# A change to a kernel

A Trainium2 kernel in Tile for eight cores. Each change is traced through the code before it is run; then its result is given, and at the end why.

## The inputs

From the reference program:

~~~python
kernel_name = 'mk_xattn_seq_d2_seqx_r2_f21963'
~~~

The reference program's inputs, by name, type and shape, before any split over the cores:

~~~text
x: bfloat16 [4, 1024, 512]
ctx_1024: bfloat16 [4, 1024, 512]
L0_xattn_Wq: bfloat16 [512, 512]
L0_xattn_bq: bfloat16 [512]
L0_xattn_Wk: bfloat16 [512, 512]
L0_xattn_bk: bfloat16 [512]
L0_xattn_Wv: bfloat16 [512, 512]
L0_xattn_bv: bfloat16 [512]
L0_xattn_Wo: bfloat16 [512, 512]
L0_xattn_bo: bfloat16 [512]
L0_xattn_gamma: bfloat16 [512]
L0_xattn_beta: bfloat16 [512]
L1_xattn_gamma: bfloat16 [512]
L1_xattn_beta: bfloat16 [512]
~~~

## The kernel

This version passes the check below.

~~~python
from concourse import bass, mybir
from concourse.masks import make_identity
from concourse.replica_groups import get_cc_xor_peer_info
BF = mybir.dt.bfloat16
FH = mybir.dt.float16
F32 = mybir.dt.float32
AF = mybir.ActivationFunctionType
ALU = mybir.AluOpType
ET = mybir.EngineType
SCALE = 1.0 / (32.0 ** 0.5)
def input_shard_spec():
    tok = (("core_a", "core_b"), "hbm", None)
    return {"x": tok, "ctx_1024": tok}
def kernel(tc, ins, outs):
    nc = tc.nc
    out = outs[0].rearrange("b s d -> (b s) d")
    out_r = out.rearrange("(r t p) d -> p r t d", r=8, p=128)
    x_in = ins["x"].rearrange("o (t p) d -> p (o t) d", p=128)
    c_in = ins["ctx_1024"].rearrange("o (t p) d -> p (o t) d", p=128)
    W = {k: ins["L0_xattn_W" + k].rearrange("(t p) d -> p t d", p=128) for k in "qkvo"}
    with (
        tc.sbuf_pool(name="cst", bufs=1) as cst,
        tc.sbuf_pool(name="pp", bufs=14) as pp,
        tc.sbuf_pool(name="pq", bufs=4) as pq,
        tc.sbuf_pool(name="wk", bufs=2) as wk,
        tc.psum_pool(name="ps_s", bufs=3) as ps_s,
        tc.psum_pool(name="ps_o", bufs=1) as ps_o,
        tc.psum_pool(name="ps_m", bufs=1) as ps_m,
    ):
        def c(shape, dt, name):
            return cst.tile(shape, dt, name=name)
        xn = c([128, 4, 512], BF, "xn")
        cn = c([128, 4, 512], BF, "cn")
        wn = {k: c([128, 4, 512], BF, "wn" + k) for k in "qkvo"}
        wT = {k: c([128, 4, 512], BF, "wT" + k) for k in "qkvo"}
        xT = c([128, 4, 512], BF, "xT")
        cT = c([128, 4, 512], BF, "cT")
        QT = [c([128, 512], FH, f"QT{i}") for i in range(4)]
        KA = [c([128, 512], FH, f"KA{i}") for i in range(4)]
        KB = [c([128, 512], FH, f"KB{i}") for i in range(4)]
        V0 = c([128, 4 * 528 + 16], BF, "V0")
        V1 = c([128, 4 * 528 + 16], BF, "V1")
        KV0 = c([128, 4, 512], BF, "KV0")
        KV1 = c([128, 4, 512], BF, "KV1")
        ks0 = c([128, 512], F32, "ks0")
        ks1 = c([128, 512], F32, "ks1")
        bqk = c([8, 128], BF, "bqk")
        bT = c([128, 8], F32, "bT")
        rows = {n: c([128, 512], BF, "r_" + n) for n in ("bv", "bo", "g0", "b0", "g1", "b1")}
        xb = c([128, 4, 512], F32, "xb")
        ident = c([128, 128], BF, "ident")
        idh = c([128, 128], FH, "idh")
        ones = c([128, 128], BF, "ones")
        avg = c([128, 128], BF, "avg")
        ek = c([128, 4, 512], F32, "ek")
        khi = c([128, 4, 512], BF, "khi")
        khl = c([128, 2, 512], BF, "khl")
        fin = c([128, 4, 512], BF, "fin")
        gat = [c([128, 7, 512], BF, f"gat{i}") for i in range(4)]
        eps = c([128, 1], F32, "eps")
        mhalf = c([128, 1], F32, "mhalf")
        OT = c([128, 4, 4, 128], FH, "OT")
        coll = tc.collective(replica_groups=[list(range(8))],
                             shared_outs=[k[:] for k in KB] + [V1[:], KV1[:], ks1[:]] + [g[:] for g in gat],
                             sems=10)
        with coll as cc, tc.manual_schedule(engines={ET.PE, ET.Activation, ET.DVE, ET.Pool, ET.SP}):
            s_k0, s_k, s_v, s_kv, s_k2, s_k3 = cc.sems[0:6]
            s_out = cc.sems[6:10]
            sp, ac = nc.sync.dma_start, nc.scalar.dma_start
            sp(out=wn["k"][:, 0:1, :], in_=W["k"][:, 0:1, :])
            ac(out=cn[:, 0:2, :], in_=c_in[:, 0:2, :])
            sp(out=wn["q"][:, 0:1, :], in_=W["q"][:, 0:1, :])
            ac(out=bqk[0:4, :], in_=ins["L0_xattn_bq"].rearrange("(a p) -> a p", p=128))
            ac(out=bqk[4:8, :], in_=ins["L0_xattn_bk"].rearrange("(a p) -> a p", p=128))
            sp(out=xn[:, 0:2, :], in_=x_in[:, 0:2, :])
            sp(out=cn[:, 2:4, :], in_=c_in[:, 2:4, :])
            sp(out=wn["v"][:], in_=W["v"])
            sp(out=xn[:, 2:4, :], in_=x_in[:, 2:4, :])
            sp(out=rows["bv"][:], in_=ins["L0_xattn_bv"][:].partition_broadcast(128))
            sp(out=wn["k"][:, 1:4, :], in_=W["k"][:, 1:4, :])
            sp(out=wn["q"][:, 1:4, :], in_=W["q"][:, 1:4, :])
            sp(out=wn["o"][:], in_=W["o"])
            for n, k in (("bo", "L0_xattn_bo"), ("g0", "L0_xattn_gamma"), ("b0", "L0_xattn_beta"),
                         ("g1", "L1_xattn_gamma"), ("b1", "L1_xattn_beta")):
                sp(out=rows[n][:], in_=ins[k][:].partition_broadcast(128))
            make_identity(nc, ident[:])
            nc.gpsimd.tensor_scalar(out=idh[:], in0=ident[:], scalar1=1.0, scalar2=0.0, op0=ALU.mult, op1=ALU.add)
            nc.gpsimd.memset(ones[:], 1.0)
            nc.gpsimd.memset(avg[:], 1.0 / 128)
            V0v = V0[:, 0:2112].rearrange("p (k h d) -> p k h d", k=4, d=33)
            nc.gpsimd.memset(V0v[:, :, :, 32:33], 1.0)
            nc.gpsimd.memset(V0[:, 2112:2128], 0.0)
            nc.gpsimd.memset(eps[:], 1e-5)
            nc.gpsimd.memset(mhalf[:], -0.5)
            pools = {"s": ps_s, "o": ps_o, "m": ps_m}
            def copy(e, o, i):
                (nc.vector.tensor_copy if e == "v" else nc.scalar.copy)(o, i)
            def trans(dst, src, t0, t1, e, pl="m"):
                n = (t1 - t0) * 128
                p = pools[pl].tile([128, 4, n], BF, name="tr", tag=pl)
                for t in range(t0, t1):
                    for dc in range(4):
                        nc.tensor.transpose(p[:, dc, (t - t0) * 128:(t - t0 + 1) * 128],
                                            src[:, t, dc * 128:(dc + 1) * 128], ident[:])
                copy(e, dst[:, :, t0 * 128:t1 * 128], p[:])
            def projT(dst, w, src, hg, c0, c1, e, pl="m"):
                bcol = hg + (4 if w == "k" else 0)
                p = pools[pl].tile([128, c1 - c0], F32, name="pj", tag=pl)
                for dc in range(4):
                    nc.tensor.matmul(p[:], lhsT=wT[w][:, dc, hg * 128:(hg + 1) * 128],
                                     rhs=src[:, dc, c0:c1], start=dc == 0, stop=dc == 3)
                if e == "v":
                    nc.vector.tensor_scalar(out=dst[hg][:, c0:c1], in0=p[:], scalar1=bT[:, bcol:bcol + 1],
                                            scalar2=None, op0=ALU.add)
                else:
                    nc.scalar.activation(out=dst[hg][:, c0:c1], in_=p[:], func=AF.Identity,
                                         bias=bT[:, bcol:bcol + 1], scale=1.0)
            def projV(kt, pl):
                p = pools[pl].tile([128, 512], F32, name="pv", tag=pl)
                for dc in range(4):
                    nc.tensor.matmul(p[:], lhsT=cT[:, dc, kt * 128:(kt + 1) * 128], rhs=wT["v"][:, dc, :],
                                     start=dc == 0, stop=dc == 3)
                nc.vector.tensor_tensor(out=V0v[:, kt, :, 0:32], in0=p[:].rearrange("p (h d) -> p h d", d=32),
                                        in1=rows["bv"][:].rearrange("p (h d) -> p h d", d=32), op=ALU.add)
            def pair_send(sem, pairs):
                for arm in tc.SwitchCoreId([ET.Pool], n=256):
                    peer = get_cc_xor_peer_info(arm.logical, 1, node_id_4=arm.node_id_4)
                    for dst, src in pairs:
                        cc.remote_dma(dst, src, remote_sem=sem, pid=peer.peer_pid,
                                      routing_id=peer.peer_routing_id, dma_engine_mask=peer.peer_dma_mask)
                cc.wait_inc(sem, 16 * len(pairs), acquire=[d for d, _ in pairs])
            def kv(dc):
                p = ps_m.tile([128, 512], F32, name="pkv", tag="m")
                for kt in range(4):
                    nc.tensor.matmul(p[:], lhsT=khi[:, kt, dc * 128:(dc + 1) * 128], rhs=cn[:, kt, :],
                                     start=kt == 0, stop=kt == 3)
                nc.vector.tensor_copy(KV0[:, dc, :], p[:])
            def ksum():
                p = ps_m.tile([128, 512], F32, name="pks", tag="m")
                for i in range(2):
                    nc.tensor.matmul(p[:], lhsT=ones[:], rhs=khl[:, i, :], start=i == 0, stop=i == 1)
                nc.vector.tensor_copy(ks0[:], p[:])
            def kvsend():
                pair_send(s_kv, [(KV1[:], KV0[:]), (ks1[:], ks0[:])])
            def kvsum():
                nc.vector.tensor_tensor(out=ks0[:], in0=ks0[:], in1=ks1[:], op=ALU.add)
                nc.vector.tensor_tensor(out=KV0[:], in0=KV0[:], in1=KV1[:], op=ALU.add)
            def kphi_e(t0, t1):
                nc.scalar.activation(out=ek[:, t0:t1], in_=cn[:, t0:t1], func=AF.Exp)
            def kphi_r(t0, t1):
                nc.scalar.activation(out=khi[:, t0:t1], in_=cn[:, t0:t1], func=AF.Relu)
            def kphi_b(t):
                g = nc.gpsimd
                nc.vector.scalar_tensor_tensor(out=ek[:, t], in0=ek[:, t], scalar=-1.0, in1=khi[:, t],
                                               op0=ALU.add, op1=ALU.min)
                g.tensor_scalar(out=khi[:, t], in0=ek[:, t], scalar1=1.0, scalar2=0.0, op0=ALU.mult, op1=ALU.add)
                if t:
                    g.tensor_tensor(out=ek[:, 0], in0=ek[:, 0], in1=ek[:, t], op=ALU.add)
            def kphi_c():
                g = nc.gpsimd
                g.tensor_scalar(out=khl[:, 0], in0=ek[:, 0], scalar1=1.0, scalar2=0.0, op0=ALU.mult, op1=ALU.add)
                g.tensor_tensor(out=khl[:, 1], in0=ek[:, 0], in1=khl[:, 0], op=ALU.subtract)
            def xbias():
                for t in range(4):
                    nc.gpsimd.tensor_tensor(out=xb[:, t], in0=xn[:, t], in1=rows["bo"][:], op=ALU.add)
            A, B = 0, 1
            steps = []
            def add(hg, q0, nq, side, kts):
                steps.append((hg, q0, nq, [(side, k) for k in kts]))
            def four(hg, q0):
                for sd in (A, B):
                    add(hg, q0, 256, sd, (0, 1)), add(hg, q0, 256, sd, (2, 3))
            for q0 in (0, 256):
                add(0, q0, 256, A, (0, 1)), add(0, q0, 256, A, (2, 3))
            add(0, 0, 256, B, (0, 1)), add(0, 0, 256, B, (2, 3))
            for hg in (1, 2, 3):
                for sd in (A, B):
                    add(hg, 0, 256, sd, (0, 1)), add(hg, 0, 256, sd, (2, 3))
            for q0 in (256, 384):
                add(0, q0, 128, B, (0, 1, 2, 3))
                for hg in (1, 2, 3):
                    add(hg, q0, 128, A, (0, 1, 2, 3)), add(hg, q0, 128, B, (0, 1, 2, 3))
            NS = len(steps)
            Stile, Ptile = {}, {}
            def emitS(n):
                hg, q0, nq, ks_ = steps[n]
                Stile[n] = [ps_s.tile([128, 2, len(ks_), nq], F32, name="S", tag="s") for _ in range(2)]
                for ki, (side, kt) in enumerate(ks_):
                    K = (KA, KB)[side][hg]
                    for h in range(4):
                        r = h * 32
                        nc.tensor.matmul(Stile[n][h // 2][:, h % 2, ki, :],
                                         lhsT=K[r:r + 32, kt * 128:(kt + 1) * 128],
                                         rhs=QT[hg][r:r + 32, q0:q0 + nq],
                                         start=True, stop=True, tile_position=(r, 0))
            def emitE(n):
                hg, q0, nq, ks_ = steps[n]
                Ptile[n] = []
                for i in range(2):
                    P = (pq if n in (2, 3) else pp).tile([128, 2, len(ks_), nq], BF, name="P")
                    nc.scalar.activation(out=P[:], in_=Stile[n][i][:], func=AF.Exp, scale=SCALE)
                    Ptile[n].append(P)
            Ot = {}
            def emitAV(n, qts, first, last, t0):
                hg, q0, nq, ks_ = steps[n]
                nqt = len(qts)
                if first:
                    Ot[0] = ps_o.tile([128, nqt, 4, 48], F32, name="O", tag="o")
                O = Ot[0]
                st = first
                for h in range(4):
                    for ki, (side, kt) in enumerate(ks_):
                        for i, qt in enumerate(qts):
                            nc.tensor.matmul(O[:, i, h, :],
                                             lhsT=Ptile[n][h // 2][:, h % 2, ki, qt * 128:(qt + 1) * 128],
                                             rhs=(V0, V1)[side][:, (kt * 16 + hg * 4 + h) * 33:(kt * 16 + hg * 4 + h) * 33 + 48],
                                             start=st,
                                             stop=last and ki == len(ks_) - 1, skip_group_check=True)
                            st = False
                if last:
                    rc = wk.tile([128, nqt, 4, 1], F32, name="rc", tag=f"rc{nqt}")
                    On = wk.tile([128, nqt, 4, 32], FH, name="On", tag=f"On{nqt}")
                    nc.vector.reciprocal(rc[:], O[:, :, :, 32:33])
                    nc.vector.tensor_tensor(out=On[:], in0=O[:, :, :, 0:32],
                                            in1=rc[:].broadcast_to([128, nqt, 4, 32]), op=ALU.mult)
                    return (hg, t0, nqt, On)
            def emitOT(a, pl="m"):
                hg, t0, nqt, On = a
                pt = pools[pl].tile([128, nqt, 128], FH, name="pt", tag=pl)
                for qt in range(nqt):
                    nc.tensor.transpose(pt[:, qt, :], On[:, qt].rearrange("p h d -> p (h d)"), idh[:])
                nc.vector.tensor_copy(OT[:, hg, t0:t0 + nqt], pt[:])
            def stats(y, key):
                st = wk.tile([128, 6], F32, name="st")
                mv = wk.tile([128, 2], F32, name="mv")
                rs = wk.tile([128, 1], F32, name="rs")
                nc.vector.bn_stats(st[:], y)
                nc.vector.bn_aggr(mv[:], st[:])
                nc.gpsimd.tensor_tensor(out=rs[:], in0=mv[:, 1:2], in1=eps[:], op=ALU.add)
                nc.gpsimd.tensor_tensor(out=rs[:], in0=rs[:], in1=mhalf[:], op=ALU.pow)
                T[key] = (y, mv, rs)
            def apply(key, o, g, b, pool):
                y, mv, rs = T[key]
                if pool:
                    nb = wk.tile([128, 1], F32, name="nb")
                    nc.gpsimd.tensor_scalar(out=nb[:], in0=mv[:, 0:1], scalar1=rs[:], scalar2=-1.0,
                                            op0=ALU.mult, op1=ALU.mult)
                    nc.gpsimd.tensor_scalar(out=y, in0=y, scalar1=rs[:], scalar2=nb[:], op0=ALU.mult, op1=ALU.add)
                    nc.gpsimd.tensor_tensor(out=y, in0=y, in1=rows[g][:], op=ALU.mult)
                    nc.gpsimd.tensor_tensor(out=o, in0=y, in1=rows[b][:], op=ALU.add)
                else:
                    u = wk.tile([128, 512], F32, name="y", tag="y")
                    nc.vector.scalar_tensor_tensor(out=u[:], in0=y, scalar=mv[:, 0:1], in1=rows[g][:],
                                                   op0=ALU.subtract, op1=ALU.mult)
                    nc.vector.scalar_tensor_tensor(out=o, in0=u[:], scalar=rs[:], in1=rows[b][:],
                                                   op0=ALU.mult, op1=ALU.add)
            T = {}
            def po_mm(p, t, hg, start):
                nc.tensor.matmul(p[:], lhsT=OT[:, hg, t], rhs=wT["o"][:, hg, :], start=start, stop=hg == 3,
                                 skip_group_check=True)
            def po_res(p, t):
                nc.tensor.matmul(p[:], lhsT=avg[:], rhs=rows["bo"][:], start=True, stop=False, skip_group_check=True)
                for dc in range(4):
                    nc.tensor.matmul(p[:, dc * 128:(dc + 1) * 128], lhsT=xT[:, dc, t * 128:(t + 1) * 128],
                                     rhs=ident[:], start=False, stop=False, skip_group_check=True)
            def tA(t):
                p = ps_m.tile([128, 512], F32, name="po", tag="m")
                for hg in range(4):
                    po_mm(p, t, hg, hg == 0)
                y = wk.tile([128, 512], F32, name="y")
                nc.vector.tensor_tensor(out=y[:], in0=p[:], in1=xb[:, t], op=ALU.add)
                stats(y[:], (t, 0))
            def tB(t):
                T[t] = wk.tile([128, 512], F32, name="x1")
                apply((t, 0), T[t][:], "g0", "b0", False)
            def tC(t):
                T[t, "e"] = wk.tile([128, 512], F32, name="eq")
                T[t, "r"] = wk.tile([128, 512], F32, name="rl")
                nc.scalar.activation(out=T[t, "e"][:], in_=T[t][:], func=AF.Exp)
                nc.vector.tensor_scalar(out=T[t, "r"][:], in0=T[t][:], scalar1=0.0, scalar2=None, op0=ALU.max)
            def tD(t, last=False):
                eq, rl = T[t, "e"], T[t, "r"]
                qb = T[t, "q"] = wk.tile([128, 512], BF, name="qb")
                if last:
                    nc.vector.scalar_tensor_tensor(out=qb[:], in0=eq[:], scalar=-1.0, in1=rl[:], op0=ALU.add, op1=ALU.min)
                nc.vector.scalar_tensor_tensor(out=eq[:], in0=eq[:], scalar=-1.0, in1=rl[:], op0=ALU.add, op1=ALU.min)
                if not last:
                    nc.vector.tensor_copy(qb[:], eq[:])
            def tail3(t, pl="m"):
                qb = T[t, "q"]
                px = pools[pl].tile([128, 4, 128], BF, name="px", tag=pl)
                for dc in range(4):
                    nc.tensor.transpose(px[:, dc], qb[:, dc * 128:(dc + 1) * 128], ident[:])
                x1T = wk.tile([128, 4, 128], BF, name="x1T")
                nc.vector.tensor_copy(x1T[:], px[:])
                T[t, "x"] = x1T
            def den(t):
                eq = T[t, "e"]
                z = wk.tile([128, 2], F32, name="z")
                T[t, "z"] = z
                nc.vector.scalar_tensor_tensor(out=eq[:], in0=eq[:], scalar=1.0, in1=ks0[:],
                                               op0=ALU.mult, op1=ALU.mult, accum_out=z[:, 0:1])
                nc.vector.tensor_scalar(out=z[:, 1:2], in0=z[:, 0:1], scalar1=1e-6, scalar2=None, op0=ALU.add)
                nc.vector.reciprocal(z[:, 0:1], z[:, 1:2])
            def pa_mm(t, ol="m"):
                pa = pools[ol].tile([128, 512], F32, name="pa", tag=ol)
                T[t, "p"] = pa
                for dc in range(4):
                    nc.tensor.matmul(pa[:], lhsT=T[t, "x"][:, dc], rhs=KV0[:, dc, :], start=dc == 0, stop=dc == 3)
            def tG(t):
                y2 = wk.tile([128, 512], F32, name="y2", tag="y")
                nc.vector.scalar_tensor_tensor(out=y2[:], in0=T[t, "p"][:], scalar=T[t, "z"][:, 0:1], in1=T[t][:],
                                               op0=ALU.mult, op1=ALU.add)
                stats(y2[:], (t, 1))
            def tH(t, pool):
                apply((t, 1), fin[:, t], "g1", "b1", pool)
            def tail_send(t):
                for arm in tc.SwitchCoreId([ET.Pool, ET.SP], n=256):
                    r = arm.logical % 8
                    if r:
                        peer = get_cc_xor_peer_info(arm.logical, r, node_id_4=arm.node_id_4)
                        cc.remote_dma(gat[t][:, r - 1], fin[:, t], remote_sem=s_out[t], pid=peer.peer_pid,
                                      routing_id=peer.peer_routing_id, dma_engine_mask=peer.peer_dma_mask)
                    else:
                        inc = 0
                        for k in range(1, 8):
                            pr = get_cc_xor_peer_info(arm.logical + k, k, node_id_4=arm.node_id_4)
                            inc += bin(pr.peer_dma_mask).count("1")
                        cc.wait_inc(s_out[t], inc, acquire=[gat[t][:]])
                        nc.sync.dma_start(out=out[t * 128:(t + 1) * 128, :], in_=fin[:, t])
                        nc.sync.dma_start(out=out_r[:, 1:8, t, :], in_=gat[t][:])
            zz = c([128, 512], BF, "zz")
            nc.vector.memset(zz[:], 0.0)
            def warm(k, pl="m"):
                p = pools[pl].tile([128, 512], F32, name="wm", tag=pl)
                for _ in range(k):
                    nc.tensor.matmul(p[:], lhsT=zz[:, 0:128], rhs=zz[:], start=True, stop=True)
            warm(5, "o")
            trans(wT["k"], wn["k"], 0, 1, "v", "m")
            warm(1, "o")
            trans(cT, cn, 0, 2, "v", "s")
            kphi_e(0, 2)
            trans(wT["q"], wn["q"], 0, 1, "a", "o")
            trans(xT, xn, 0, 2, "v", "s")
            pb = ps_m.tile([128, 8], BF, name="pb", tag="m")
            nc.tensor.transpose(pb[:], bqk[:], ident[0:8, 0:8])
            nc.vector.tensor_copy(bT[:], pb[:])
            projT(KA, "k", cT, 0, 0, 256, "v", "s")
            kphi_e(2, 4)
            kphi_r(0, 2)
            projT(QT, "q", xT, 0, 0, 256, "a", "o")
            trans(cT, cn, 2, 4, "v", "s")
            emitS(0)
            kphi_r(2, 4)
            L = lambda f, *a, **k: (lambda: f(*a, **k))
            pend, P3 = [], {}
            def ot(pl="m"):
                for a in pend:
                    emitOT(a, pl)
                pend.clear()
            b2, lo, hi = (0, 1), (0,), (1,)
            order = [(0, [(n, b2) for n in (0, 1, 4, 5)])]
            order += [(0, [(n, b2) for n in range(6 + 4 * i, 10 + 4 * i)]) for i in range(3)]
            for t, qs, base in ((2, lo, 18), (3, hi, 25)):
                order.append((t, [(2, qs), (3, qs), (base, lo)]))
                order += [(t, [(base + 1 + 2 * i, lo), (base + 2 + 2 * i, lo)]) for i in range(3)]
            seq = [(n, qs, i == 0, i == len(g) - 1, t) for t, g in order for i, (n, qs) in enumerate(g)]
            def av():
                r = emitAV(*seq.pop(0))
                if r:
                    pend.append(r)
            def last_po():
                P3[0] = ps_s.tile([128, 512], F32, name="po3", tag="s")
                po_res(P3[0], 3)
                po_mm(P3[0], 3, 0, False)
            def proj(w, hg, pl, c0=0, c1=512):
                if w == "k":
                    return L(projT, KA, "k", cT, hg, c0, c1, "v", pl)
                return L(projT, QT, "q", xT, hg, c0, c1, "v", pl)
            def wtr(w, t0, t1, pl):
                return L(trans, wT[w], wn[w], t0, t1, "v", pl)
            PRE = {
                0: [L(trans, xT, xn, 2, 4, "v", "m"), proj("k", 0, "o", 256, 512),
                    L(pair_send, s_k0, [(KB[0][:], KA[0][:])])],
                1: [proj("q", 0, "m", 256, 512)],
            }
            POST = {
                0: [wtr("v", 0, 2, "o")],
                1: [wtr("v", 2, 4, "o"), wtr("k", 1, 2, "m")],
                2: [L(projV, 0, "o"), wtr("q", 1, 2, "m")],
                3: [proj("k", 1, "o"), L(pair_send, s_k, [(KB[1][:], KA[1][:])]), proj("q", 1, "m", 0, 256)],
                4: [L(projV, 1, "o"), L(projV, 2, "m")],
                5: [L(projV, 3, "o"), L(pair_send, s_v, [(V1[:], V0[:])]), wtr("k", 2, 4, "m")],
                6: [av, proj("k", 2, "m"), av, L(pair_send, s_k2, [(KB[2][:], KA[2][:])])],
                7: [av, wtr("q", 2, 4, "m"), L(xbias)],
                8: [proj("q", 2, "m", 0, 256), av, L(kphi_b, 0)],
                9: [ot, av, av, wtr("o", 0, 2, "m"), L(kphi_b, 1)],
                10: [av, proj("k", 3, "m"), L(pair_send, s_k3, [(KB[3][:], KA[3][:])]), L(kphi_b, 2)],
                11: [av, proj("q", 3, "m", 0, 256), L(kphi_b, 3)],
                12: [ot, av, av, wtr("o", 2, 4, "m"), L(kphi_c)],
                13: [av, L(kv, 0)],
                14: [av, L(kv, 1)],
                15: [ot, av, L(kv, 2)],
                16: [av, proj("q", 1, "m", 256, 512)],
                17: [av, L(kv, 3)],
                18: [av, proj("q", 2, "m", 256, 512), L(ksum), L(kvsend)],
                19: [ot, av, av, av, L(tA, 0)],
                20: [ot, av, proj("q", 3, "m", 256, 512), L(tB, 0)],
                21: [av, L(tA, 1)],
                22: [ot, av, L(kvsum), L(tB, 1), L(tC, 0), L(warm, 1)],
                23: [av, L(tD, 0), L(warm, 2)],
                24: [ot, av, L(tail3, 0), L(den, 0), L(tC, 1)],
                25: [av, L(pa_mm, 0), L(tG, 0), L(tD, 1)],
                26: [ot, av, av, av, L(tA, 2), L(tH, 0, True)],
                27: [ot, av, L(tail3, 1), L(tB, 2), L(den, 1)],
                28: [av, L(pa_mm, 1), L(tG, 1), L(tC, 2), L(tail_send, 0)],
                29: [ot, av, L(warm, 1), L(tD, 2), L(tH, 1, True)],
                30: [av, L(tail3, 2), L(den, 2), L(last_po)],
                31: [ot, av, L(pa_mm, 2), L(tail_send, 1)],
                32: [av],
            }
            for n in range(NS + 1):
                if n < NS:
                    emitE(n)
                for f_ in PRE.get(n, ()):
                    f_()
                if n + 1 < NS:
                    emitS(n + 1)
                for f_ in POST.get(n, ()):
                    f_()
                if n == 31:
                    for hg in (1, 2):
                        po_mm(P3[0], 3, hg, False)
            ot("s")
            assert not seq
            po_mm(P3[0], 3, 3, False)
            stats(P3[0][:], (3, 0))
            tB(3), tC(3)
            tG(2)
            tD(3, True)
            tail3(3, "s")
            tH(2, True)
            tail_send(2)
            den(3)
            pa_mm(3, "s")
            tG(3)
            tH(3, False)
            tail_send(3)
~~~

## The check

Each version is built for the chip and then run in the instruction-level simulator with its race detector on. The run must end, and the outputs must be finite and agree with the reference within bounds. A version can fail by a data race, a semaphore race, a deadlock, NaN or inf, wrong values, a read of memory that it has not written, or a refusal by the build. The simulator fills memory that was never written with NaN and refuses most reads of bytes that still belong to an earlier tile. Tile gives a tile its slot at its first write; tiles of one tag take their slots in the order in which the code first writes them, while other ready work may be reordered; a deadlock over slots is found when the kernel is built. The race detector takes semaphore waits and drains, with what follows from them, as order. Queue order serves between TensorE's matmuls and transposes, except in the row-tile case below; on another engine it does not order a compute instruction's write after an earlier compute instruction's read, whatever the distance. It also counts as data races, when nothing orders them, two engines on one PSUM bank and 32-partition quadrant, reads included; two matmuls from different row tiles of one tiling mode into one bank and quadrant; and two Pool instructions in which different Q7 cores both read or both write the same 16 partitions, the cores being counted from each operand's start partition. A wait on an engine's compute instruction covers its earlier compute instructions. Most reads of SBUF or PSUM bytes last written under another tensor's name are refused, padding included.

## Change 1, to the kernel above

~~~diff
--- before.py
+++ after.py
@@ -20,7 +20,8 @@
     W = {k: ins["L0_xattn_W" + k].rearrange("(t p) d -> p t d", p=128) for k in "qkvo"}
     with (
         tc.sbuf_pool(name="cst", bufs=1) as cst,
-        tc.sbuf_pool(name="pp", bufs=14) as pp,
+        tc.sbuf_pool(name="pp", bufs=12) as pp,
+        tc.sbuf_pool(name="yp", bufs=4) as yp,
         tc.sbuf_pool(name="pq", bufs=4) as pq,
         tc.sbuf_pool(name="wk", bufs=2) as wk,
         tc.psum_pool(name="ps_s", bufs=3) as ps_s,
@@ -41,7 +42,8 @@
         V0 = c([128, 4 * 528 + 16], BF, "V0")
         V1 = c([128, 4 * 528 + 16], BF, "V1")
         KV0 = c([128, 4, 512], BF, "KV0")
-        KV1 = c([128, 4, 512], BF, "KV1")
+        KV1 = c([128, 2, 512], BF, "KV1")
+        KV2 = c([128, 2, 512], BF, "KV2")
         ks0 = c([128, 512], F32, "ks0")
         ks1 = c([128, 512], F32, "ks1")
         bqk = c([8, 128], BF, "bqk")
@@ -61,11 +63,11 @@
         mhalf = c([128, 1], F32, "mhalf")
         OT = c([128, 4, 4, 128], FH, "OT")
         coll = tc.collective(replica_groups=[list(range(8))],
-                             shared_outs=[k[:] for k in KB] + [V1[:], KV1[:], ks1[:]] + [g[:] for g in gat],
-                             sems=10)
+                             shared_outs=[k[:] for k in KB] + [V1[:], KV1[:], KV2[:], ks1[:]] + [g[:] for g in gat],
+                             sems=11)
         with coll as cc, tc.manual_schedule(engines={ET.PE, ET.Activation, ET.DVE, ET.Pool, ET.SP}):
-            s_k0, s_k, s_v, s_kv, s_k2, s_k3 = cc.sems[0:6]
-            s_out = cc.sems[6:10]
+            s_k0, s_k, s_v, s_kv, s_k2, s_k3, s_kvb = cc.sems[0:7]
+            s_out = cc.sems[7:11]
             sp, ac = nc.sync.dma_start, nc.scalar.dma_start
             sp(out=wn["k"][:, 0:1, :], in_=W["k"][:, 0:1, :])
             ac(out=cn[:, 0:2, :], in_=c_in[:, 0:2, :])
@@ -140,11 +142,15 @@
                 for i in range(2):
                     nc.tensor.matmul(p[:], lhsT=ones[:], rhs=khl[:, i, :], start=i == 0, stop=i == 1)
                 nc.vector.tensor_copy(ks0[:], p[:])
-            def kvsend():
-                pair_send(s_kv, [(KV1[:], KV0[:]), (ks1[:], ks0[:])])
-            def kvsum():
-                nc.vector.tensor_tensor(out=ks0[:], in0=ks0[:], in1=ks1[:], op=ALU.add)
-                nc.vector.tensor_tensor(out=KV0[:], in0=KV0[:], in1=KV1[:], op=ALU.add)
+            def kvsend_a():
+                pair_send(s_kv, [(KV1[:, 0:2], KV0[:, 0:2])])
+            def kvsum_a():
+                nc.gpsimd.tensor_tensor(out=KV0[:, 0:2], in0=KV0[:, 0:2], in1=KV1[:, 0:2], op=ALU.add)
+            def kvsend_b():
+                pair_send(s_kvb, [(KV2[:], KV0[:, 2:4]), (ks1[:], ks0[:])])
+            def kvsum_b():
+                nc.gpsimd.tensor_tensor(out=ks0[:], in0=ks0[:], in1=ks1[:], op=ALU.add)
+                nc.gpsimd.tensor_tensor(out=KV0[:, 2:4], in0=KV0[:, 2:4], in1=KV2[:], op=ALU.add)
             def kphi_e(t0, t1):
                 nc.scalar.activation(out=ek[:, t0:t1], in_=cn[:, t0:t1], func=AF.Exp)
             def kphi_r(t0, t1):
@@ -249,7 +255,7 @@
                     nc.gpsimd.tensor_tensor(out=y, in0=y, in1=rows[g][:], op=ALU.mult)
                     nc.gpsimd.tensor_tensor(out=o, in0=y, in1=rows[b][:], op=ALU.add)
                 else:
-                    u = wk.tile([128, 512], F32, name="y", tag="y")
+                    u = yp.tile([128, 512], F32, name="y", tag="y")
                     nc.vector.scalar_tensor_tensor(out=u[:], in0=y, scalar=mv[:, 0:1], in1=rows[g][:],
                                                    op0=ALU.subtract, op1=ALU.mult)
                     nc.vector.scalar_tensor_tensor(out=o, in0=u[:], scalar=rs[:], in1=rows[b][:],
@@ -267,12 +273,12 @@
                 p = ps_m.tile([128, 512], F32, name="po", tag="m")
                 for hg in range(4):
                     po_mm(p, t, hg, hg == 0)
-                y = wk.tile([128, 512], F32, name="y")
+                y = yp.tile([128, 512], F32, name="y", tag="y")
                 nc.vector.tensor_tensor(out=y[:], in0=p[:], in1=xb[:, t], op=ALU.add)
                 stats(y[:], (t, 0))
-            def tB(t):
+            def tB(t, pool=False):
                 T[t] = wk.tile([128, 512], F32, name="x1")
-                apply((t, 0), T[t][:], "g0", "b0", False)
+                apply((t, 0), T[t][:], "g0", "b0", pool)
             def tC(t):
                 T[t, "e"] = wk.tile([128, 512], F32, name="eq")
                 T[t, "r"] = wk.tile([128, 512], F32, name="rl")
@@ -285,7 +291,7 @@
                     nc.vector.scalar_tensor_tensor(out=qb[:], in0=eq[:], scalar=-1.0, in1=rl[:], op0=ALU.add, op1=ALU.min)
                 nc.vector.scalar_tensor_tensor(out=eq[:], in0=eq[:], scalar=-1.0, in1=rl[:], op0=ALU.add, op1=ALU.min)
                 if not last:
-                    nc.vector.tensor_copy(qb[:], eq[:])
+                    nc.gpsimd.tensor_scalar(out=qb[:], in0=eq[:], scalar1=1.0, scalar2=0.0, op0=ALU.mult, op1=ALU.add)
             def tail3(t, pl="m"):
                 qb = T[t, "q"]
                 px = pools[pl].tile([128, 4, 128], BF, name="px", tag=pl)
@@ -308,7 +314,7 @@
                 for dc in range(4):
                     nc.tensor.matmul(pa[:], lhsT=T[t, "x"][:, dc], rhs=KV0[:, dc, :], start=dc == 0, stop=dc == 3)
             def tG(t):
-                y2 = wk.tile([128, 512], F32, name="y2", tag="y")
+                y2 = yp.tile([128, 512], F32, name="y2", tag="y")
                 nc.vector.scalar_tensor_tensor(out=y2[:], in0=T[t, "p"][:], scalar=T[t, "z"][:, 0:1], in1=T[t][:],
                                                op0=ALU.mult, op1=ALU.add)
                 stats(y2[:], (t, 1))
@@ -400,25 +406,26 @@
                 12: [ot, av, av, wtr("o", 2, 4, "m"), L(kphi_c)],
                 13: [av, L(kv, 0)],
                 14: [av, L(kv, 1)],
-                15: [ot, av, L(kv, 2)],
-                16: [av, proj("q", 1, "m", 256, 512)],
-                17: [av, L(kv, 3)],
-                18: [av, proj("q", 2, "m", 256, 512), L(ksum), L(kvsend)],
+                15: [ot, av, L(kv, 2), L(kvsend_a)],
+                16: [av, L(kv, 3), L(kvsum_a)],
+                17: [av, proj("q", 1, "m", 256, 512), L(ksum), L(kvsend_b)],
+                18: [av, proj("q", 2, "m", 256, 512), L(kvsum_b)],
                 19: [ot, av, av, av, L(tA, 0)],
-                20: [ot, av, proj("q", 3, "m", 256, 512), L(tB, 0)],
+                20: [ot, av, proj("q", 3, "m", 256, 512), L(tB, 0, True)],
                 21: [av, L(tA, 1)],
-                22: [ot, av, L(kvsum), L(tB, 1), L(tC, 0), L(warm, 1)],
-                23: [av, L(tD, 0), L(warm, 2)],
-                24: [ot, av, L(tail3, 0), L(den, 0), L(tC, 1)],
-                25: [av, L(pa_mm, 0), L(tG, 0), L(tD, 1)],
-                26: [ot, av, av, av, L(tA, 2), L(tH, 0, True)],
-                27: [ot, av, L(tail3, 1), L(tB, 2), L(den, 1)],
-                28: [av, L(pa_mm, 1), L(tG, 1), L(tC, 2), L(tail_send, 0)],
-                29: [ot, av, L(warm, 1), L(tD, 2), L(tH, 1, True)],
-                30: [av, L(tail3, 2), L(den, 2), L(last_po)],
-                31: [ot, av, L(pa_mm, 2), L(tail_send, 1)],
+                22: [ot, av, L(tB, 1, True), L(warm, 1)],
+                23: [av, L(tC, 0), L(warm, 2)],
+                24: [ot, av, L(tD, 0), L(tC, 1), L(warm, 1)],
+                25: [av, L(tail3, 0), L(den, 0), L(tD, 1)],
+                26: [ot, av, av, av, L(tA, 2)],
+                27: [ot, av, L(pa_mm, 0), L(tB, 2), L(den, 1), L(tG, 0)],
+                28: [av, L(tail3, 1), L(tC, 2), L(tH, 0, True), L(tail_send, 0)],
+                29: [ot, av, L(pa_mm, 1), L(tD, 2), L(tG, 1)],
+                30: [av, L(pa_mm, 2), L(den, 2), L(tH, 1, True), L(tail_send, 1), L(tG, 2)],
+                31: [ot, av, L(last_po), L(tH, 2, True)],
                 32: [av],
             }
+            PRE[30] = [L(tail3, 2)]
             for n in range(NS + 1):
                 if n < NS:
                     emitE(n)
@@ -434,15 +441,48 @@
             ot("s")
             assert not seq
             po_mm(P3[0], 3, 3, False)
+            warm(10, "o")
+            tail_send(2)
             stats(P3[0][:], (3, 0))
-            tB(3), tC(3)
-            tG(2)
-            tD(3, True)
-            tail3(3, "s")
-            tH(2, True)
-            tail_send(2)
+            y, mv, rs = T[3, 0]
+            u = yp.tile([128, 512], F32, name="y", tag="y")
+            x1 = T[3] = wk.tile([128, 512], F32, name="x1")
+            eq = T[3, "e"] = wk.tile([128, 512], F32, name="eq")
+            rl = wk.tile([128, 512], F32, name="rl")
+            qb = wk.tile([128, 512], BF, name="qb")
+            x1T = wk.tile([128, 4, 128], BF, name="x1T")
+            H = [slice(0, 256), slice(256, 512)]
+            nc.vector.scalar_tensor_tensor(out=u[:], in0=y, scalar=mv[:, 0:1], in1=rows["g0"][:],
+                                           op0=ALU.subtract, op1=ALU.mult)
+            for h in H:
+                nc.vector.scalar_tensor_tensor(out=x1[:, h], in0=u[:, h], scalar=rs[:], in1=rows["b0"][:, h],
+                                               op0=ALU.mult, op1=ALU.add)
+            for h in H:
+                nc.scalar.activation(out=eq[:, h], in_=x1[:, h], func=AF.Exp)
+                nc.scalar.activation(out=rl[:, h], in_=x1[:, h], func=AF.Relu)
+            for i, h in enumerate(H):
+                nc.vector.scalar_tensor_tensor(out=qb[:, h], in0=eq[:, h], scalar=-1.0, in1=rl[:, h],
+                                               op0=ALU.add, op1=ALU.min)
+                px = pools["sm"[i]].tile([128, 2, 128], BF, name="px", tag="sm"[i])
+                for dc in range(2):
+                    nc.tensor.transpose(px[:, dc], qb[:, i * 256 + dc * 128:i * 256 + (dc + 1) * 128], ident[:])
+                copy("va"[i], x1T[:, 2 * i:2 * i + 2], px[:])
+            nc.vector.scalar_tensor_tensor(out=eq[:], in0=eq[:], scalar=-1.0, in1=rl[:], op0=ALU.add, op1=ALU.min)
             den(3)
-            pa_mm(3, "s")
-            tG(3)
+            y2 = yp.tile([128, 512], F32, name="y2", tag="y")
+            st2 = wk.tile([128, 2, 6], F32, name="st2")
+            pas = [pools["so"[i]].tile([128, 256], F32, name="pa", tag="so"[i]) for i in range(2)]
+            for i, h in enumerate(H):
+                for dc in range(4):
+                    nc.tensor.matmul(pas[i][:], lhsT=x1T[:, dc], rhs=KV0[:, dc, h], start=dc == 0, stop=dc == 3)
+                nc.vector.scalar_tensor_tensor(out=y2[:, h], in0=pas[i][:], scalar=T[3, "z"][:, 0:1], in1=x1[:, h],
+                                               op0=ALU.mult, op1=ALU.add)
+                nc.vector.bn_stats(st2[:, i], y2[:, h])
+            mv = wk.tile([128, 2], F32, name="mv")
+            rs = wk.tile([128, 1], F32, name="rs")
+            nc.vector.bn_aggr(mv[:], st2[:])
+            nc.gpsimd.tensor_tensor(out=rs[:], in0=mv[:, 1:2], in1=eps[:], op=ALU.add)
+            nc.gpsimd.tensor_tensor(out=rs[:], in0=rs[:], in1=mhalf[:], op=ALU.pow)
+            T[3, 1] = (y2[:], mv, rs)
             tH(3, False)
             tail_send(3)
~~~

### Trace

1. The diff, in order.
 - Pools: `pp` goes from 14 to 12 buffers, and a new `yp` has 4. `wk` keeps 2.
 - `KV1` shrinks to [128,2,512] and `KV2` of the same shape is new. Both are in `shared_outs`. `sems` goes from 10 to 11, with `s_kvb` at index 6 and `s_out` at 7:11.
 - `kvsend`/`kvsum` split into a and b halves, and the sums move to Pool.
 - Tag "y" moves from `wk` to `yp` in `apply`, `tA` and `tG`.
 - `tB` gains a `pool` argument. The `qb` copy in `tD` moves to Pool.
 - POST rows 15 to 31 are reordered, and `PRE[30]` is added with `tail3(2)`.
 - The end is unrolled into halves, with PSUM tags s, m and o, new `wk` tiles and a new tag `st2`.

2. Does `pp` with 12 buffers still hold the P tiles? Each step outside 2 and 3 writes two. AV order is 0,1,4,5, then 6 to 17, then the later groups. At `emitE(6)` steps 0,1,4,5,6 are live, which is 10 tiles. POST[6] pops 0 and 1, so at `emitE(7)` steps 4 to 7 remain unread in program order, 8 tiles. `emitE(8)` reuses step 0's slots, whose AV stands earlier in the code. From step 19 on, at most a few steps are open: at n=26, steps 25 and 26. Every wait points backwards, so this closes.

3. SBUF space: `pp` loses 2 × 2048 B. `yp` adds 4 × 2048 B. `wk` loses tag "y", 2 × 2048 B. The net is 0. `KV1` and `KV2` together are 4096 B, the old `KV1`. `st2` adds 2 × 48 B plus padding. In KiB, the main terms are: constants about 147, `pp` 24, `pq` 8, `yp` 8, `wk` about 18 (x1, eq and rl 12; qb and x1T 4; On 1.5; small tiles). That is near 205 against about 208 usable, as the before version also was, with growth near 0.1 KiB. No refusal shows here.

4. Are the halved sends fed and received correctly? `kvsend_a` sits in row 15 after `kv(2)`; `kv(0)` and `kv(1)` wrote `KV0[:, 0:2]` in rows 13 and 14. `wait_inc(s_kv, 16 * 1)` acquires `KV1`. `kvsend_b` in row 17 follows `kv(3)` (row 16) and `ksum`, sends two pairs and waits for 32 on its own `s_kvb`. Each receiving tensor has one write, and the two semaphores are never shared. `kvsum_a` overwrites `KV0[:, 0:2]`, which the outgoing DMA is still reading unless completion is tracked. The old `kvsum` overwrote `KV0` in place after the same kind of send, and the lines of `remote_dma` are not printed. The sums read and write SBUF only, which Pool allows, and all operands start at partition 0.

5. Tag "y" in `yp`, first writes in code order: `tA(0)` #0, `tA(1)` #1, `tA(2)` #2, the `u` of `tB(2)` #3, `tG(0)` #4, `tG(1)` #5, `tG(2)` #6, the final `u` #7, `y2` #8, the `u` of `tH(3)` #9. #4 takes #0's slot, last used by `tB(0, True)` in row 20. #5 takes #1's, freed by `tB(1)` in row 22. #6 takes #2's, freed by `tB(2)` in row 27. #8 takes #4's, freed by `tH(0)` in row 28. #9 takes #5's, freed by `tH(1)` in row 30. All releases precede the reuse.

6. The other tile that lives from `tB` to `tG` is `T[t] = wk.tile([128, 512], F32, name="x1")`, with 2 slots. First writes: T[0] in row 20, T[1] in row 22, T[2] in row 27, T[3] at the end. T[2] must wait for T[0]. Who reads T[0] last? `tG` has `in1=T[t][:]`, so `tG(0)` does. Its new place is `27: [ot, av, L(pa_mm, 0), L(tB, 2), L(den, 1), L(tG, 0)]`. Within that row `tB(2)` comes before `tG(0)`.

7. Run row 27 on DVE. `tB(2)` has `pool=False`, so `apply` first writes `u` (#3, free) and then issues `scalar_tensor_tensor(out=o ...)` with `o = T[2]`. Both `x1` slots are held: T[0] awaits `tG(0)`, and T[1] awaits `tG(1)` in row 29. So the write to T[2] needs `tG(0)` finished. `tG(0)` is also `nc.vector` work, queued after `tB(2)` and `den(1)`. VectorE is strict FIFO by the Trainium skill's TensorE page, so `tG(0)` cannot overtake on the engine. The wait closes on itself.

8. Could the scheduler place `tG(0)` earlier? The block is opened with `tc.manual_schedule(engines={ET.PE, ET.Activation, ET.DVE, ET.Pool, ET.SP})`, which names DVE, so code order on DVE is what the line asks for. Its implementation is left out. In the before version row 25 held `tG(0)` and row 27 held `tB(2)`, so T[0] was released before T[2] was written; the reorder removed exactly that.

9. The remaining `wk` tags. `mv`: (0,0), (1,0), (2,0), (0,1), (1,1), (2,1), (3,0), final. Each reuse follows the reader two places back, for example (2,1) in row 30 after `tH(0)` in row 28. `eq`: `tC(2)` in row 28 follows `den(0)` in row 25. `x1T`: `tail3(2)` in PRE[30] follows `pa_mm(0)` in row 27. `z`: `den(2)` in row 30 follows `tG(0)`. `qb`: `tD(2)` in row 29 follows `tail3(0)` in row 25. Only `x1` points forward.

10. PSUM at "m": `pa_mm(0)` in row 27 is read by `tG(0)` in the same row, before `tail3(1)` takes the bank in row 28. `pa_mm(2)` in row 30 is read by `tG(2)` before `ot` in row 31. The ending's `pas` use tags s and o, whose earlier tiles are read or finished by then. The new shapes of 256 fp32 columns fit a bank.

11. Weighing: pools, sends and the PSUM tags close. The `x1` slots do not. A third tile in a tag of two is written before the first tile's last reader, on the same in-order engine, whatever the timing. The builder looks for slot deadlocks, so the failure is expected there, before any run. The remaining doubt is whether the scheduler may still move `tG(0)` ahead.

Verdict before the run: it deadlocks (chance of passing: 6 in 100).

### Result

The version deadlocked.

~~~text
concourse.bass_interp.DeadlockException: Deadlock detected!
Tile x1_3650 (needed by I-3653, InstTensorScalarPtr from kernel.py::261) is waiting for a slot of tag 'x1' (without tag= or offset=, a tile's tag is its name) of pool 'wk' (bufs=2); all of that tag's slots are held by x1_3259, x1_3363.
Tile px_3709 (needed by I-3710, InstMatmult from kernel.py::299) is waiting for a slot of tag 'm' of pool 'ps_m' (bufs=1); all of that tag's slots are held by pa_3645.
If the tiles on a line above must be live at the same time, raise bufs= for their tag or give some of them another tag.
Core 0, ins I-3655, InstTensorScalarPtr from kernel.py::307 deadlocked waiting for instruction I-3653, InstTensorScalarPtr from kernel.py::261 to start in instruction I-3655
Core 0, ins I-3656, InstTensorScalarPtr from kernel.py::309 deadlocked waiting for instruction I-3655, InstTensorScalarPtr from kernel.py::307 to complete in instruction I-3656
Core 0, ins I-3657, InstReciprocal from kernel.py::310 deadlocked waiting for instruction I-3656, InstTensorScalarPtr from kernel.py::309 to complete in instruction I-3657
Core 0, ins I-3657, InstReciprocal from kernel.py::310 deadlocked waiting for instruction I-3655, InstTensorScalarPtr from kernel.py::307 to complete in instruction I-3657
Core 0, ins I-3659, InstTensorScalarPtr from kernel.py::318 deadlocked waiting for instruction I-3657, InstReciprocal from kernel.py::310 to start in instruction I-3659
Core 0, ins I-3663, InstBNStats from kernel.py::243 deadlocked waiting for instruction I-3659, InstTensorScalarPtr from kernel.py::318 to complete in instruction I-3663
Core 0, ins I-3664, InstBNStatsAggregate from kernel.py::244 deadlocked waiting for instruction I-3663, InstBNStats from kernel.py::243 to complete in instruction I-3664
Core 0, ins I-3665, InstTensorTensor from kernel.py::245 deadlocked waiting for instruction I-3664, InstBNStatsAggregate from kernel.py::244 to complete in instruction I-3665
[cut]
~~~

## Trying a fix

Steps 6 and 7 found this fault: I-3653, the write of x1_3650, waits while x1_3259 and x1_3363 hold both slots. px_3709 waiting behind pa_3645 follows from it. The first reader-release must precede tB(2); moving tG(0) ahead supplies that without extra SBUF.

~~~diff
--- before.py
+++ after.py
@@ -419,5 +419,5 @@
                 25: [av, L(tail3, 0), L(den, 0), L(tD, 1)],
                 26: [ot, av, av, av, L(tA, 2)],
-                27: [ot, av, L(pa_mm, 0), L(tB, 2), L(den, 1), L(tG, 0)],
+                27: [ot, av, L(pa_mm, 0), L(tG, 0), L(tB, 2), L(den, 1)],
                 28: [av, L(tail3, 1), L(tC, 2), L(tH, 0, True), L(tail_send, 0)],
                 29: [ot, av, L(pa_mm, 1), L(tD, 2), L(tG, 1)],
~~~

With tG(0) first, its inputs come from pa_mm(0), den(0) and tB(0), all earlier, and T[0] is released before T[2] is written. In tag y, tG(0) becomes the fourth tile and the u of tB(2) the fifth, taking a slot freed in row 22. No space is added. The other wk tags and bank m reuse released slots. The remaining risk is a hidden race in the in-place KV0 sums or the unrolled ending. Chance of passing: 85 in 100.

The patched version passed the check.

The run confirms that the build and the simulator accept the order; the patched version was not run on a chip. The patch cures the cycle. It gives up placing `tB(2)` and `den(1)` ahead of `tG(0)`, so both now queue behind its wait for `pa_mm(0)`. By the same slot count, putting only `tB(2)` last would also break the cycle; that order was not run. The forecast's "a slot freed in row 22" is off: in step 5's rotation the fifth tile takes #0's slot, freed in row 20.

## Why change 1 failed

The deciding rule is in the code (`bufs=2` on `wk`, the row order, the manual schedule naming DVE) and in the message's slot line: a tile beyond `bufs` cannot be written until an earlier one of its tag has had its last use. Before the change, `tG(0)` stood in row 25 and `tB(2)` in row 27, so T[0] was released in time.

On a chip. The build stops while the instructions are being ordered, so no program exists and nothing reaches a chip.

The trace in hindsight. The forecast before the first run was right. Steps 6 and 7 decided it. Step 8 left the scheduler open because the body of `tc.manual_schedule` is not printed; I-3655 waiting for I-3653 to start shows that the order held. Step 4 is false in "waits for 32 on its own `s_kvb`": `cc.wait_inc` only declares 32, and later accesses of `KV2` and `ks1` wait. Step 4 also left open the in-place sums, since `remote_dma` is not printed; the patched version keeps those lines and passes. The patched version also got past the build with the space that step 3 estimated.

To carry over. When software-pipelined steps are reordered under a manual schedule, check for each tag with N buffers that, at a new tile's first write, the last uses of the tiles holding its N slots do not all stand behind that write, either in the queue of one in-order engine or through work that depends on that write.
